# A change to a kernel

A Trainium2 kernel in Tile. Each change is traced through the code before it is run; then its result is given, and at the end why.

## The inputs

From the reference program:

~~~python
kernel_name = 'mk_gnn_resnorm_d1_gnn_r8_36cd62'
_drawn_inputs = setup_inputs
def setup_inputs(seed: int=0):
    np.random.seed(seed)
    _w = jnp.asarray
    def _rec_inputs():
        import jax
        import jax.numpy as jnp
        _gk = jax.random.key(seed)
        x = -0.000202 + 1 * jax.random.normal(jax.random.fold_in(_gk, 1), (12500, 128), jnp.float32)
        _s = jax.random.randint(jax.random.fold_in(_gk, 2), (100000,), 0, 12500, jnp.int32)
        _d = jax.random.randint(jax.random.fold_in(_gk, 3), (100000,), 0, 12500, jnp.int32)
        _loop = jnp.arange(12500, dtype=jnp.int32)
        src = jnp.concatenate([_s, _d, _loop])
        dst = jnp.concatenate([_d, _s, _loop])
        _o = jnp.argsort(dst, stable=True)
        src = src[_o]
        dst = dst[_o]
        edge_attr_128 = -4.21973e-05 + 0.999841 * jax.random.normal(jax.random.fold_in(_gk, 11), (212500, 128), jnp.float32)
        return (x, src, dst, edge_attr_128)
    x, src, dst, edge_attr_128 = _rec_inputs()
    def _L0_gnn_setup():
        import jax, jax.numpy as jnp
        import numpy as np
        NUM_HEADS = 8
        BN_EPS = 1e-05
        ATTN_EPS = 1e-06
        key = jax.random.key(seed)
        N, E, D = (6250, 75000, 128)
        ks = jax.random.split(key, 7)
        s = 1.0 / np.sqrt(D).astype(np.float32)
        return {'x': jax.random.normal(ks[0], (N, D), jnp.float32), 'edge_attr': jax.random.normal(ks[1], (E, D), jnp.float32), 'WQ': jax.random.normal(ks[2], (D, D), jnp.float32) * s, 'WK': jax.random.normal(ks[3], (D, D), jnp.float32) * s, 'WV': jax.random.normal(ks[4], (D, D), jnp.float32) * s, 'WE': jax.random.normal(ks[5], (D, D), jnp.float32) * s, 'bn_gamma': jnp.ones((D,), jnp.float32), 'bn_beta': jnp.zeros((D,), jnp.float32), 'edge_index': jax.random.randint(ks[6], (2, E), 0, N, dtype=jnp.int32)}
    _L0_gnn_all = _L0_gnn_setup()
    _L0_gnn_in = {k: v for k, v in _L0_gnn_all.items() if k in ('WQ', 'WK', 'WV', 'WE', 'bn_gamma', 'bn_beta')}
    del _L0_gnn_all
    return {'x': x, 'src': src, 'dst': dst, 'edge_attr_128': edge_attr_128, 'L0_gnn_WQ': _L0_gnn_in['WQ'], 'L0_gnn_WK': _L0_gnn_in['WK'], 'L0_gnn_WV': _L0_gnn_in['WV'], 'L0_gnn_WE': _L0_gnn_in['WE'], 'L0_gnn_bn_gamma': _L0_gnn_in['bn_gamma'], 'L0_gnn_bn_beta': _L0_gnn_in['bn_beta']}
def setup_inputs(seed=0):
    import zlib
    import numpy as np
    out = dict(_drawn_inputs(seed))
    spreads = {'L0_gnn_bn_gamma': (1.0, 0.2), 'L0_gnn_bn_beta': (0.0, 0.1)}
    factors = {}
    for name, (base, spread) in spreads.items():
        noise = np.random.default_rng([zlib.crc32(name.encode()), seed]).standard_normal(out[name].shape)
        drawn = base * np.exp(spread * noise) if base else spread * noise
        out[name] = jnp.asarray(drawn.astype(out[name].dtype))
    for name, factor in factors.items():
        out[name] = (out[name] * factor).astype(out[name].dtype)
    return out
~~~

## The kernel

This version passes the check below.

~~~python
from contextlib import ExitStack
import concourse.bass as bass
import concourse.tile as tile
from concourse import mybir
from concourse.bass import ds
from concourse._compat import with_exitstack
F32 = mybir.dt.float32
BF16 = mybir.dt.bfloat16
I32 = mybir.dt.int32
AF = mybir.ActivationFunctionType
OP = mybir.AluOpType
AX = mybir.AxisListType
ET = mybir.EngineType
P = 128
H = 8
DH = 16
W = P + H
G = 8
CH = 512
NSLOT = 9
NX = 8
EARLY = 4
RUN = 27
ROWS = 8
FIRST_ROW = 5
ROW_LAG = 3
LAST = [5]
def plan(N, T):
    last = list(LAST)
    n, r = divmod(T - sum(last), G)
    assert n > 1
    if r == 1:
        last[0] += 1
    sizes = [G] * n + [r] * (r > 1) + last
    starts = [sum(sizes[:g]) for g in range(len(sizes))]
    cuts = list(range(0, N - 64, CH)) + [N - 64, N]
    due = {}
    thr = [0.0] * len(sizes)
    for j, c in enumerate(cuts[1:]):
        need = (c + (64 if c < N - CH else 24)) * T
        g = next((g for g, t in enumerate(starts) if t * N >= need), None)
        if g is not None:
            due.setdefault(g, []).append(j)
            thr[g] = float(c)
    return sizes, starts, cuts, due, thr
def row_groups(sizes):
    span = P // ROWS + ROW_LAG
    return list(range(max(FIRST_ROW + span, NX), sizes.count(G), P // ROWS))
@with_exitstack
def gnn_kernel(
    ctx: ExitStack,
    tc: tile.TileContext,
    x: bass.AP,
    xT: bass.AP,
    src: bass.AP,
    rsrc: bass.AP,
    dst: bass.AP,
    dstb: bass.AP,
    eaT: bass.AP,
    wq: bass.AP,
    wk: bass.AP,
    wv: bass.AP,
    we: bass.AP,
    gamma: bass.AP,
    beta: bass.AP,
    thr: bass.AP,
    out: bass.AP,
    slow_only: bool = False,
):
    nc = tc.nc
    N, D = out.shape
    T = src.shape[1]
    NG = dstb.shape[1]
    sizes, starts, cuts, due, _ = plan(N, T)
    NCH = len(cuts) - 1
    assert D == P and NG == len(sizes)
    ctx.enter_context(tc.manual_schedule())
    consts = ctx.enter_context(tc.tile_pool(name="consts", bufs=1))
    dram = ctx.enter_context(tc.tile_pool(name="dram", bufs=1, space=bass.MemoryType.DRAM))
    rows = ctx.enter_context(tc.tile_pool(name="rows", bufs=1))
    lps = ExitStack()
    wp = lps.enter_context(tc.tile_pool(name="work", bufs=2))
    psp = lps.enter_context(tc.tile_pool(name="psum", bufs=1, space=bass.MemoryType.PSUM))
    kvd = dram.tile([N, 2 * P], F32, name="kvd")
    nxg = min(NX, sum(k == G for k in sizes))
    srcs = consts.tile([P, T], I32, name="srcs")
    nc.scalar.dma_start(srcs[:, :nxg * G], src[:, :nxg * G])
    w_kv = consts.tile([P, 2 * P], F32, name="w_kv")
    nc.sync.dma_start(w_kv[:, :P], wk)
    nc.sync.dma_start(w_kv[:, P:], wv)
    hx = consts.tile([P, N + P], F32, name="hx")
    cut = min(RUN * G, sizes.count(G) * G)
    loaded = [0]
    def load_xT(upto):
        while loaded[0] < min(upto, N):
            c = loaded[0]
            n = min(512 if c < 1024 else 1024, N - c)
            nc.sync.dma_start(hx[:, c:c + n], xT[:, c:c + n])
            loaded[0] += n
    load_xT(1024)
    base_i = consts.tile([P, NG], I32, name="base_i")
    rel_i = consts.tile([P, T], I32, name="rel_i")
    rel = rel_i.bitcast(F32)
    w_q = consts.tile([P, P], F32, name="w_q")
    w_e = consts.tile([P, P], F32, name="w_e")
    gb = consts.tile([P, 2], F32, name="gb")
    def load_rest():
        nc.scalar.dma_start(base_i, bass.AP(tensor=dstb.tensor, offset=dstb.offset, ap=[[0, P], [1, NG]]))
        nc.scalar.dma_start(rel_i[:, :cut], dst[:, :cut])
        nc.scalar.dma_start(row_ids, rsrc)
        nc.scalar.dma_start(w_q, wq)
        nc.scalar.dma_start(w_e, we)
        nc.scalar.dma_start(srcs[:, nxg * G:cut], src[:, nxg * G:cut])
    def load_last():
        nc.scalar.dma_start(rel_i[:, cut:], dst[:, cut:])
        nc.scalar.dma_start(srcs[:, cut:], src[:, cut:])
        nc.scalar.dma_start(gb[:, 0:1], gamma)
        nc.scalar.dma_start(gb[:, 1:2], beta)
    io_i = wp.tile([P, 4, P], I32, name="xt", bufs=2)[:, 0, :]
    nc.gpsimd.iota(io_i, pattern=[[1, P]], base=0, channel_multiplier=0)
    pi_i = consts.tile([P, 1], I32, name="pi_i")
    nc.gpsimd.iota(pi_i, pattern=[[0, 1]], base=0, channel_multiplier=1)
    iota = consts.tile([P, P], F32, name="iota")
    nc.vector.tensor_copy(iota, io_i)
    piota = consts.tile([P, 1], F32, name="piota")
    nc.vector.tensor_copy(piota, pi_i)
    ident = consts.tile([P, P], F32, name="ident")
    nc.vector.tensor_scalar(ident, iota, piota, None, op0=OP.is_equal)
    ident_b = consts.tile([P, P], BF16, name="ident_b")
    nc.vector.tensor_copy(ident_b, ident)
    cent = consts.tile([P, P], F32, name="cent")
    nc.vector.tensor_scalar(cent, ident, -1.0 / P, None, op0=OP.add)
    ones = consts.tile([P, 1], F32, name="ones")
    nc.vector.memset(ones, 1.0)
    eps = consts.tile([P, 1], F32, name="eps")
    nc.vector.memset(eps, 1e-5)
    nc.vector.memset(hx[:, N:], 0.0)
    stats = consts.tile([P, NCH, 6], F32, name="stats")
    KV, XG, SLOT, PAIR = {}, {}, {}, {}
    free = list(range(NSLOT))
    pending = list(range(nxg, NG))
    table = [False]
    def slot(i):
        return rows.tile([P, 2 * G * P], F32, name=f"slot{i}")
    def kv_view(g, t):
        SLOT[g] = t[0]
        v = t[1].rearrange("p (g d) -> p g d", d=2 * P)
        KV[g] = lambda a, b, c, n=P: (v[:, a:b, c:c + n] if g not in by_row or b < G else
                                      by_row[g][:, :, c:c + n])
    def gather(out, table, e):
        nc.gpsimd.indirect_dma_start(out=out, out_offset=None, in_=table,
                                     in_offset=bass.IndirectOffsetOnAxis(ap=srcs[:, e:e + 1], axis=0))
    by_row = {g: None for g in row_groups(sizes)}
    fill = {}
    for k, g in enumerate(by_row):
        for i in range(P // ROWS):
            fill[g - ROW_LAG - P // ROWS + i] = (g, k, i)
    row_ids = consts.tile([P // ROWS, len(by_row) * ROWS], I32, name="row_ids")
    def parts(g, a, b):
        return [(a, b - 1), (b - 1, b)] if g in by_row and b == G else [(a, b)]
    def fetch_rows(g, k, i):
        if i == 0:
            by_row[g] = rows.tile([P, 1, 2 * P], F32, name="byrow", bufs=2)
        _, ids = nc.values_load_multi_w_load_instructions(
            row_ids[i:i + 1, k * ROWS:(k + 1) * ROWS], engines=(ET.SP,), min_val=0, max_val=N - 1,
            skip_runtime_bounds_check_because="node ids")
        for p, r in enumerate(ids, i * ROWS):
            nc.sync.dma_start(by_row[g][p:p + 1, 0, :], kvd[ds(r, 1), :])
    def load_kv():
        while free and pending and table[0]:
            g = pending.pop(0)
            i = free.pop(0)
            kv_view(g, (i, slot(i)))
            for j in range(sizes[g] - (g in by_row)):
                gather(KV[g](j, j + 1, 0, 2 * P).rearrange("p a d -> p (a d)"), kvd, starts[g] + j)
    for g in range(nxg):
        if g % 2 == 0:
            PAIR[g // 2] = free.pop(0)
            t = slot(PAIR[g // 2])
        XG[g] = t[:, (g % 2) * G * P:(g % 2 + 1) * G * P].rearrange("p (g d) -> p g d", d=P)
        for j in range(G):
            gather(XG[g][:, j, :], x, g * G + j)
    turn = [0]
    def evac(o, i, act=None):
        turn[0] += 1
        if act or (act is None and turn[0] % 2):
            nc.scalar.activation(o, i, AF.Copy)
        else:
            nc.vector.tensor_copy(o, i)
    def wide():
        t = psp.tile([P, 4, P], F32, name=("ps_e", "ps_q")[turn[0] % 2], bufs=2)
        return t.rearrange("p (a b) d -> p a (b d)", b=2)
    def turned():
        return psp.tile([P, 4, P], F32, name="ps_t", bufs=2)
    XT = {}
    def turn_x(g, a, act=None):
        XT[g, a] = wp.tile([P, 4, P], F32, name="xt", bufs=2)
        ps = turned()
        for j in range(4):
            nc.tensor.transpose(ps[:, j, :], XG[g][:, a + j, :], ident)
        evac(XT[g, a], ps, act)
    def project(g, a, ps_kv, act=None):
        for c in (0, 2):
            ps = ps_kv()
            for j in (0, 1):
                nc.tensor.matmul(ps[:, j, :], XT[g, a][:, c + j, :], w_kv, start=True, stop=True)
            evac(KV[g](a + c, a + c + 2, 0, 2 * P), ps, act)
        if a and (g % 2 or g == nxg - 1):
            free.append(PAIR[g // 2])
            load_kv()
    def within(f, g):
        if 0 <= g < NG:
            f(g)
    runs = []
    for g, k in enumerate(sizes):
        if runs and runs[-1][2] == k and runs[-1][1] - runs[-1][0] < RUN:
            runs[-1][1] = g + 1
        else:
            runs.append([g, g + 1, k])
    def vw(a, r):
        return a[:, starts[r[0]]:starts[r[0]] + (r[1] - r[0]) * r[2]].rearrange("p (g k) -> p g k", k=r[2])
    def bc(a, r):
        return a[:, r[0]:r[1], None].to_broadcast([P, r[1] - r[0], r[2]])
    base_f = consts.tile([P, NG], F32, name="base_f")
    lim = consts.tile([P, NG], F32, name="lim")
    keep = consts.tile([P, NG], F32, name="keep")
    carry = consts.tile([P, NG], F32, name="carry")
    def locate():
        nc.vector.tensor_copy(base_f, base_i)
        nc.vector.tensor_sub(lim[:, :NG - 1], base_f[:, 1:], base_f[:, :NG - 1])
        nc.vector.memset(lim[:, NG - 1:], float(P))
        nc.vector.tensor_scalar(keep, lim, piota, None, op0=OP.is_gt)
        nc.vector.tensor_scalar(carry, lim, piota, None, op0=OP.is_equal)
        nc.vector.tensor_scalar(lim, lim, float(P - 1), None, op0=OP.min)
    def place(r):
        nc.vector.tensor_copy(vw(rel, r), vw(rel_i, r))
        nc.vector.tensor_tensor(vw(rel, r), vw(rel, r), bc(base_f, r), op=OP.subtract)
    mv = consts.tile([P, 2], F32, name="mv")
    ab = consts.tile([P, 2], F32, name="ab")
    def norm_factors():
        nc.vector.bn_aggr(mv, stats)
        nc.scalar.activation(ab[:, 0:1], mv[:, 1:2], AF.Sqrt, bias=eps)
        nc.vector.reciprocal(ab[:, 0:1], ab[:, 0:1])
        nc.vector.tensor_mul(ab[:, 0:1], ab[:, 0:1], gb[:, 0:1])
        nc.vector.tensor_mul(ab[:, 1:2], ab[:, 0:1], mv[:, 0:1])
        nc.vector.tensor_sub(ab[:, 1:2], gb[:, 1:2], ab[:, 1:2])
    def shift_tiles():
        t = rows.tile([P, 4, 2 * P], F32, name="t", bufs=4)
        shift3, rows3 = t[:, 0, :65], t[:65, 1, :P // 2].bitcast(BF16)
        nc.vector.memset(rows3, 0.0)
        nc.vector.memset(shift3, 0.0)
        for r in (0, 32, 64):
            nc.vector.memset(rows3[r:r + 1, :], 1.0)
        return rows3, shift3
    warm = consts.tile([P, 1], F32, name="warm")
    bad = consts.tile([P, len(runs) + 1], F32, name="bad")
    bad_i = consts.tile([1, 1], I32, name="bad_i")
    def check(i):
        if i < len(runs):
            tmp = wp.tile([P, 4, P], F32, name="xt", bufs=2).rearrange("p a b -> p (a b)")[:, :RUN * G] \
                .rearrange("p (g k) -> p g k", k=G)
            r = runs[i]
            v = tmp[:, :r[1] - r[0], :r[2]]
            nc.vector.tensor_tensor(v, vw(rel, r), bc(lim, r), op=OP.is_gt)
            nc.vector.scalar_tensor_tensor(v, vw(rel, r), 0.0, v, op0=OP.is_lt, op1=OP.add,
                                           accum_out=bad[:, i:i + 1])
        elif i == len(runs):
            t, thr_s = (wp.tile([P, 4, P], F32, name="xt", bufs=2).rearrange("p a b -> p (a b)")[0:1, :NG]
                        for _ in range(2))
            assert NG <= 4 * P
            nc.sync.dma_start(thr_s, thr)
            nc.vector.memset(bad[:, i:], 0.0)
            nc.vector.tensor_tensor(t, base_f[0:1, :], thr_s, op=OP.is_lt)
            nc.vector.tensor_reduce(bad[0:1, i:], t, axis=AX.X, op=OP.add)
        elif i == len(runs) + 1:
            t = wp.tile([P, 1], F32, name="bad1", bufs=1)
            nc.vector.tensor_reduce(t, bad, axis=AX.X, op=OP.add)
            if slow_only:
                nc.vector.memset(t, 1.0)
            ps = psp.tile([P, P], F32, name="ps_m", bufs=1)
            nc.tensor.matmul(ps[0:1, 0:1], t, ones, start=True, stop=True)
            nc.vector.tensor_copy(bad_i, ps[0:1, 0:1])
    B4 = 4 * P
    NY = -(-N // B4)
    XR = {}
    todo = list(range(NY))
    def width(i):
        return min(B4, N - i * B4)
    def load_x():
        t = slot(free.pop(0))
        for k in range(4):
            if todo:
                i = todo.pop(0)
                XR[i] = t[:, k * B4:(k + 1) * B4]
                nc.sync.dma_start(XR[i][:, :width(i)], xT[:, i * B4:i * B4 + width(i)])
    EA, OH, OT, Q3, XW, BASE, MSG, QE, EH, OS, AT, AGG, OB = ({} for _ in range(13))
    def nt(g):
        return sizes[g]
    def halves(g):
        n = nt(g)
        return [(0, min(4, n))] + ([(4, n)] if n > 4 else [])
    def load(g):
        n = nt(g)
        EA[g] = wp.tile([P, G, P], F32, name="ea", bufs=3)
        nc.sync.dma_start(EA[g][:, :n, :].rearrange("p a b -> p (a b)"),
                          eaT[:, starts[g] * P:(starts[g] + n) * P])
    def project_main(g):
        half = [rows.tile([P, 4, 2 * P], F32, name="t", bufs=4) for _ in range(2)]
        KV[g] = lambda a, b, c, n=P: half[a // 4][:, a % 4:a % 4 + b - a, c:c + n]
        turn_x(g, 0, True)
        turn_x(g, 4, True)
        yield
        for a in (0, 4):
            project(g, a, lambda: turned().rearrange("p (a b) d -> p a (b d)", b=2), True)
            yield
    def q_window(g):
        b = nc.values_load(base_i[0:1, g:g + 1], engines=(ET.Activation,), min_val=0, max_val=N,
                           skip_runtime_bounds_check_because="a node id")
        BASE[g] = b
        XW[g] = wp.tile([P, P], F32, name="xw", bufs=4)
        nc.scalar.activation(XW[g], hx[:, ds(b, P)], AF.Copy)
    def onehot(g):
        n = nt(g)
        OB[g] = wp.tile([P, G, P], BF16, name="ob", bufs=2)
        nc.vector.tensor_tensor(OB[g][:, :n, :], iota[:, None, :].to_broadcast([P, n, P]),
                                rel[:, starts[g]:starts[g] + n, None].to_broadcast([P, n, P]), op=OP.is_equal)
    def transposes(g):
        n = nt(g)
        OT[g] = wp.tile([P, G, P], BF16, name="ot", bufs=2)
        ps = psp.tile([P, G, P], BF16, name="ps_t", bufs=2)
        for j in range(n):
            nc.tensor.transpose(ps[:, j, :], OB[g][:, j, :], ident_b)
        nc.scalar.activation(OT[g][:, :n, :], ps[:, :n, :], AF.Copy)
    def widen(g):
        n = nt(g)
        OH[g] = wp.tile([P, G, P], F32, name="oh", bufs=2)
        nc.scalar.activation(OH[g][:, :n, :], OB[g][:, :n, :], AF.Copy)
    PQ, QR = {}, {}
    def q_mm(g):
        PQ[g] = psp.tile([P, P], F32, name="ps_m", bufs=1)
        nc.tensor.matmul(PQ[g], XW[g], w_q, start=True, stop=True)
    def q_hi(g):
        Q3[g] = wp.tile([P, 3, P], BF16, name="q3", bufs=2)
        nc.scalar.activation(Q3[g][:, 0, :], PQ[g], AF.Copy, scale=0.25)
    def q_mid(g):
        QR[g] = wp.tile([P, P], F32, name="qr", bufs=1)
        nc.vector.scalar_tensor_tensor(QR[g], PQ[g], 0.25, Q3[g][:, 0, :], op0=OP.mult, op1=OP.subtract)
        nc.scalar.activation(Q3[g][:, 1, :], QR[g], AF.Copy)
    def q_lo(g):
        nc.vector.tensor_sub(Q3[g][:, 2, :], QR[g], Q3[g][:, 1, :])
    def ehqe(g):
        steps = project_main(g) if g < nxg and g not in SLOT else iter(())
        next(steps, None)
        if g:
            within(q_mm, g + 1)
            within(q_hi, g + 1)
        QE[g], EH[g] = [], []
        for i, (a, b) in enumerate(halves(g)):
            if i:
                yield
            next(steps, None)
            eh = psp.tile([P, 4, P], F32, name="ps_e", bufs=2)
            qe = psp.tile([P, 4, P], F32, name="ps_q", bufs=2)
            for j in range(a, b):
                for k in range(3):
                    nc.tensor.matmul(qe[:, j - a, :], OT[g][:, j, :], Q3[g][:, k, :],
                                     start=(k == 0), stop=(k == 2))
            for j in range(a, b):
                nc.tensor.matmul(eh[:, j - a, :], EA[g][:, j, :], w_e, start=True, stop=True)
            QE[g].append(qe)
            EH[g].append(eh)
    PR, SS, RZ = {}, {}, {}
    def products(g):
        PR[g] = wp.tile([P, G, P], F32, name="p", bufs=1)
        for i, (a, b) in enumerate(halves(g)):
            for c, d in parts(g, a, b):
                nc.vector.tensor_tensor(PR[g][:, c:d, :], KV[g](c, d, 0), QE[g][i][:, c - a:d - a, :], op=OP.mult)
        for i, (a, b) in enumerate(halves(g)):
            nc.vector.tensor_tensor(PR[g][:, a:b, :], PR[g][:, a:b, :], EH[g][i][:, :b - a, :], op=OP.mult)
    def scores(g):
        n = nt(g)
        SS[g] = wp.tile([P, G, H], F32, name="s", bufs=1)
        nc.vector.tensor_reduce(SS[g][:, :n, :], PR[g][:, :n, :].rearrange("p t (h d) -> p t h d", d=DH),
                                axis=AX.X, op=OP.add)
    def clip_exp(g):
        n = nt(g)
        nc.vector.tensor_scalar(SS[g][:, :n, :], SS[g][:, :n, :], 5.0, -5.0, op0=OP.min, op1=OP.max)
        MSG[g] = wp.tile([P, G, W], F32, name="msg", bufs=1)
        nc.scalar.activation(MSG[g][:, :n, P:], SS[g][:, :n, :], AF.Exp)
        if g == NG - 1:
            nc.scalar.activation(warm, eps, AF.Sqrt)
    def message(g):
        for a, b in (halves(g) if g < nxg and g not in SLOT else parts(g, 0, sizes[g])):
            nc.vector.tensor_tensor(
                MSG[g][:, a:b, :P].rearrange("p t (h d) -> p t h d", d=DH),
                KV[g](a, b, P).rearrange("p t (h d) -> p t h d", d=DH),
                MSG[g][:, a:b, P:, None].to_broadcast([P, b - a, H, DH]), op=OP.mult)
        if g in SLOT:
            free.append(SLOT[g])
            load_kv()
    def gather_sum(g):
        n = nt(g)
        AGG[g] = psp.tile([P, W], F32, name="ps_a", bufs=1)
        for j in range(n):
            if g and j == n - 1:
                nc.tensor.matmul(AGG[g][0:1, :], carry[:, g - 1:g], OS[g - 1], start=False, stop=False)
            nc.tensor.matmul(AGG[g], OH[g][:, j, :], MSG[g][:, j, :], start=(j == 0), stop=(j == n - 1))
    def sums_out(g):
        OS[g] = wp.tile([P, W], F32, name="os", bufs=2)
        nc.scalar.activation(OS[g], AGG[g], AF.Copy)
    def denom(g):
        RZ[g] = wp.tile([P, H], F32, name="rz", bufs=2)
        nc.vector.tensor_scalar(RZ[g], OS[g][:, P:], 1e-6, None, op0=OP.add)
    def recip(g):
        nc.vector.reciprocal(RZ[g], RZ[g])
    def attn(g):
        AT[g] = wp.tile([P, P], F32, name="at", bufs=1)
        nc.vector.scalar_tensor_tensor(
            AT[g].rearrange("p (h d) -> p h d", d=DH), OS[g][:, :P].rearrange("p (h d) -> p h d", d=DH),
            keep[:, g:g + 1], RZ[g][:, :, None].to_broadcast([P, H, DH]), op0=OP.mult, op1=OP.mult)
    def add_x(g):
        ps = psp.tile([P, P], F32, name="ps_m", bufs=1)
        nc.tensor.matmul(ps, AT[g], ident, start=True, stop=False)
        nc.tensor.matmul(ps, ident, XW[g], start=False, stop=True)
        nc.scalar.activation(hx[:, ds(BASE[g], P)], ps, AF.Copy)
    def bn_part(j):
        nc.vector.bn_stats(stats[:, j, :], hx[:, cuts[j]:cuts[j + 1]])
    NB = -(-N // P)
    def table_rows(b):
        t = rows.tile([P, 4, 2 * P], F32, name="t", bufs=4)
        for q in range(b, min(b + 4, NB), 2):
            ps = wide()
            m = min(2, NB - q)
            for i in range(m):
                n = min(P, N - (q + i) * P)
                nc.tensor.matmul(ps[:n, i, :], hx[:, (q + i) * P:(q + i) * P + n], w_kv, start=True, stop=True)
            fl = min(m, N // P - q)
            if fl:
                evac(t[:, q - b:q - b + fl, :], ps[:, :fl, :])
            if fl < m:
                nc.vector.tensor_copy(t[:n, q - b + fl, :], ps[:n, fl, :])
        full = min(4, N // P - b)
        if full > 0:
            nc.sync.dma_start(kvd[b * P:(b + full) * P, :].rearrange("(c p) d -> p c d", p=P), t[:, :full, :])
        if b + 4 > N // P and N % P:
            r0 = N // P * P
            nc.sync.dma_start(kvd[r0:N, :], t[:N - r0, N // P - b, :])
    NQ = -(-NB // 4)
    early = min(EARLY, nxg)
    piece = {}
    for k in range(2 * early):
        piece.setdefault(3 + k * (NQ - 4) // (2 * early), []).append((k // 2, 4 * (k % 2)))
    steps = [[(locate,)], [(place, runs[0])], [(onehot, 0), (q_window, 0)], [(transposes, 0), (q_mm, 0), (q_hi, 0)],
             [(q_mid, 0)], [(q_lo, 0), (q_window, 1), (onehot, 1)], [(transposes, 1), (q_mm, 1), (q_hi, 1)],
             [(q_mid, 1)], [(q_lo, 1)]]
    first_step = min(NQ // 3, NQ - len(steps))
    for q in range(NQ):
        load_xT((q + 5) * 4 * P)
        if q == 2:
            load_rest()
        for g, a in piece.get(q, []):
            if a == 0:
                i = free.pop(0)
                kv_view(g, (i, slot(i)))
            turn_x(g, a)
        table_rows(4 * q)
        for g, a in piece.get(q, []):
            project(g, a, wide)
        if q == NQ - 4:
            within(load, 0)
        k = q - first_step
        if 0 <= k < len(steps):
            for f, *a in steps[k]:
                f(*a)
    within(q_window, 2)
    table[0] = True
    load_kv()
    within(load, 1)
    within(load, 2)
    widen(0)
    for _ in ehqe(0):
        pass
    done = set()
    first_check, every = NG // 8, max(1, NG // (2 * len(runs) + 4))
    assert first_check + every * (len(runs) + 1) < NG
    for g in range(NG + 1):
        within(load, g + 3)
        if g in fill:
            fetch_rows(*fill[g])
        within(sums_out, g - 1)
        halves_left = ehqe(g + 1) if g + 1 < NG else iter(())
        next(halves_left, None)
        within(products, g)
        within(scores, g)
        within(denom, g - 1)
        within(clip_exp, g)
        for _ in halves_left:
            pass
        within(recip, g - 1)
        within(q_mid, g + 2)
        within(attn, g - 1)
        within(widen, g + 1)
        within(onehot, g + 2)
        within(transposes, g + 2)
        within(q_lo, g + 2)
        within(message, g)
        if g == 2:
            load_last()
        for r in runs[1:]:
            if g == max(0, r[0] - 10):
                place(r)
        if g >= first_check and (g - first_check) % every == 0:
            check((g - first_check) // every)
        while free and todo and not pending:
            load_x()
        within(add_x, g - 1)
        within(q_window, g + 3)
        within(gather_sum, g)
        if g == NG // 2:
            three = shift_tiles()
        if g == NG - 2:
            flag = [nc.values_load(bad_i[0:1, 0:1], min_val=0, max_val=1 << 20,
                                   skip_runtime_bounds_check_because="a count")]
        for j in due.get(g, []):
            bn_part(j)
            done.add(j)
    for j in range(NCH):
        if j not in done:
            bn_part(j)
    norm_factors()
    lps.close()
    with tc.If(flag[0] != 0):
        any_order(tc, N, T, hx, xT, src, dst, eaT, w_q, w_e, kvd, dram, ident, stats, cuts)
        norm_factors()
    fin = ctx.enter_context(tc.tile_pool(name="fin", bufs=3))
    fps = ctx.enter_context(tc.tile_pool(name="fps", bufs=8, space=bass.MemoryType.PSUM))
    Y, PY, V = {}, {}, {}
    pairs = [[i] for i in range(min(2, NY))] + [list(range(i, min(i + 2, NY))) for i in range(2, NY - 1, 2)]
    if pairs[-1][-1] < NY - 1:
        pairs.append([NY - 1])
    if len(pairs[-1]) > 1 and width(NY - 1) < B4:
        pairs[-1:] = [[NY - 2], [NY - 1]]
    def blocks(i):
        n = width(i)
        return [(k, min(P, n - k * P)) for k in range(-(-n // P))]
    rows3, shift3 = three
    nc.vector.tensor_copy(shift3[:, 0:65:32], ab[:, 1:2].to_broadcast([P, 3]))
    row_ps = fps.tile([P, 4, P], F32, name="ps_y", bufs=8)[:65, 0, :]
    nc.tensor.matmul(row_ps, shift3, cent, start=True, stop=True)
    row = fin.tile([65, P], BF16, name="row", bufs=1)
    rest = fin.tile([65, P], F32, name="rest", bufs=1)
    def shift_row():
        nc.vector.tensor_copy(row, row_ps)
        nc.vector.tensor_sub(rest, row_ps, row)
        nc.vector.tensor_copy(row[32:33], rest[32:33])
        nc.vector.tensor_copy(row[64:65], rest[64:65])
        nc.vector.tensor_sub(row[64:65], rest[64:65], row[64:65])
    def residual(i):
        c, n = i * B4, width(i)
        Y[i] = fin.tile([P, B4], F32, name="y", bufs=6)
        y, h = Y[i][:, :n], hx[:, c:c + n]
        if i in on_vector:
            nc.vector.scalar_tensor_tensor(y, h, ab[:, 0:1], XR[i][:, :n], op0=OP.mult, op1=OP.add)
        else:
            eng = nc.gpsimd if i else nc.vector
            eng.tensor_scalar(y, h, ab[:, 0:1], ab[:, 1:2], op0=OP.mult, op1=OP.add)
            eng.tensor_tensor(y, y, XR[i][:, :n], op=OP.add)
        if i == 0:
            shift_row()
    def centred(i):
        PY[i] = fps.tile([P, 4, P], F32, name="ps_y", bufs=8)
        whole = i in on_vector
        if whole:
            nc.tensor.matmul(PY[i], rows3, row[:, None, :].to_broadcast([65, 4, P]), start=True, stop=False)
        for k, m in blocks(i):
            nc.tensor.matmul(PY[i][:m, k, :], Y[i][:, k * P:k * P + m], cent, start=not whole,
                             stop=(k == 3 or not whole))
    def variance(p):
        v = fin.tile([P, 2, 4, 2], F32, name="v", bufs=4)
        V[p[0]] = v
        sq = fin.tile([P, P], F32, name="sq")
        if blocks(p[-1])[-1][1] < P:
            nc.vector.memset(v, 1.0)
        for h, i in enumerate(p):
            if i in by_stats:
                bn = fin.tile([P, 4, 6], F32, name="bn", bufs=2)
                for k in range(4):
                    nc.vector.bn_stats(bn[:, k, :], PY[i][:, k, :])
                for k in range(4):
                    nc.vector.bn_aggr(v[:, h, k, :], bn[:, k, :])
            else:
                for k, m in blocks(i):
                    nc.scalar.activation(sq[:m], PY[i][:m, k, :], AF.Square, scale=P ** -0.5,
                                         accum_out=v[:m, h, k, 1:2])
        nc.scalar.activation(spread(p), spread(p), AF.Sqrt, bias=eps)
    def spread(p):
        nb = len(blocks(p[-1]))
        return V[p[0]][:, :len(p), :nb, 1]
    def scaled(p):
        v = V[p[0]]
        nc.vector.reciprocal(spread(p), spread(p))
        o = fin.tile([P, 2, 4, P], F32, name="o")
        for h, i in enumerate(p):
            bl = blocks(i)
            c, fb = i * B4, sum(m == P for _, m in bl)
            if fb:
                nc.vector.tensor_tensor(o[:, h, :fb, :], PY[i][:, :fb, :],
                                        v[:, h, :fb, 1:2].to_broadcast([P, fb, P]), op=OP.mult)
                nc.sync.dma_start(out[c:c + fb * P, :].rearrange("(c p) d -> p c d", p=P), o[:, h, :fb, :])
            for k, m in bl[fb:]:
                nc.vector.tensor_scalar(o[:m, h, k, :], PY[i][:m, k, :], v[:m, h, k, 1:2], None, op0=OP.mult)
                nc.sync.dma_start(out[c + k * P:c + k * P + m, :], o[:m, h, k, :])
    on_vector = {i for i in range(2, NY, 2) if width(i) == B4}
    by_stats = {i for i in range(5, NY, 8) if width(i) == B4}
    for i in range(len(pairs) + 4):
        for f, k in ((residual, i), (centred, i - 1), (variance, i - 1), (scaled, i - 2)):
            if 0 <= k < len(pairs):
                if f in (residual, centred):
                    for c in pairs[k]:
                        f(c)
                else:
                    f(pairs[k])
def any_order(tc, N, T, hx, xT, src, dst, eaT, w_q, w_e, kvd, dram, ident, stats, cuts):
    nc = tc.nc
    NB = -(-N // P)
    qd = dram.tile([NB * P + P, P], F32, name="qd")
    acc = dram.tile([NB * P + P, W], F32, name="acc")
    with tc.tile_pool(name="ao", bufs=1) as ap, \
            tc.tile_pool(name="ao_ps", bufs=1, space=bass.MemoryType.PSUM) as pp:
        nc.sync.dma_start(hx[:, :N], xT)
        zero = ap.tile([P, W], F32, name="zero")
        nc.vector.memset(zero, 0.0)
        for b in range(NB + 1):
            nc.sync.dma_start(acc[b * P:(b + 1) * P, :], zero)
            qs = ap.tile([P, P], F32, name="qs", bufs=2)
            if b < NB:
                n = min(P, N + P - b * P)
                ps = pp.tile([P, P], F32, name="ps_q", bufs=2)
                nc.tensor.matmul(ps[:n], hx[:, b * P:b * P + n], w_q, start=True, stop=True)
                nc.vector.tensor_copy(qs[:n], ps[:n])
            else:
                nc.vector.memset(qs, 0.0)
            nc.sync.dma_start(qd[b * P:(b + 1) * P, :], qs)
        si = ap.tile([P, 1], I32, name="si")
        di = ap.tile([P, 1], I32, name="di")
        df = ap.tile([P, 1], F32, name="df")
        ea = ap.tile([P, P], F32, name="ea1")
        kv = ap.tile([P, 2 * P], F32, name="kv1")
        qe = ap.tile([P, P], F32, name="qe1")
        ac = ap.tile([P, W], F32, name="ac1")
        sel = ap.tile([P, P], F32, name="sel")
        s = ap.tile([P, H], F32, name="s1")
        msg = ap.tile([P, W], F32, name="msg1")
        with tc.For_i(0, T) as t:
            nc.sync.dma_start(si, src[:, ds(t, 1)])
            nc.sync.dma_start(di, dst[:, ds(t, 1)])
            nc.sync.dma_start(ea, eaT[:, ds(t * P, P)])
            nc.gpsimd.indirect_dma_start(out=kv, out_offset=None, in_=kvd,
                                         in_offset=bass.IndirectOffsetOnAxis(ap=si[:, :1], axis=0))
            nc.gpsimd.indirect_dma_start(out=qe, out_offset=None, in_=qd,
                                         in_offset=bass.IndirectOffsetOnAxis(ap=di[:, :1], axis=0))
            nc.gpsimd.indirect_dma_start(out=ac, out_offset=None, in_=acc,
                                         in_offset=bass.IndirectOffsetOnAxis(ap=di[:, :1], axis=0))
            nc.vector.tensor_copy(df, di)
            dt = pp.tile([P, P], F32, name="ps_d")
            nc.tensor.transpose(dt, df.to_broadcast([P, P]), ident)
            nc.vector.tensor_scalar(sel, dt, df, None, op0=OP.is_equal)
            eh = pp.tile([P, P], F32, name="ps_e1")
            nc.tensor.matmul(eh, ea, w_e, start=True, stop=True)
            nc.vector.scalar_tensor_tensor(qe, qe, 0.25, kv[:, :P], op0=OP.mult, op1=OP.mult)
            nc.vector.tensor_tensor(qe, qe, eh, op=OP.mult)
            nc.vector.tensor_reduce(s, qe.rearrange("p (h d) -> p h d", d=DH), axis=AX.X, op=OP.add)
            nc.vector.tensor_scalar(s, s, 5.0, -5.0, op0=OP.min, op1=OP.max)
            nc.scalar.activation(msg[:, P:], s, AF.Exp)
            nc.vector.tensor_tensor(
                msg[:, :P].rearrange("p (h d) -> p h d", d=DH), kv[:, P:].rearrange("p (h d) -> p h d", d=DH),
                msg[:, P:, None].to_broadcast([P, H, DH]), op=OP.mult)
            sm = pp.tile([P, W], F32, name="ps_s")
            nc.tensor.matmul(sm, sel, msg, start=True, stop=True)
            nc.vector.tensor_add(ac, ac, sm)
            nc.gpsimd.indirect_dma_start(out=acc, out_offset=bass.IndirectOffsetOnAxis(ap=di[:, :1], axis=0),
                                         in_=ac, in_offset=None)
        for b in range(NB):
            n = min(P, N - b * P)
            a = ap.tile([P, W], F32, name="a", bufs=2)
            nc.sync.dma_start(a, acc[b * P:(b + 1) * P, :])
            r = ap.tile([P, H], F32, name="r", bufs=2)
            nc.vector.tensor_scalar(r, a[:, P:], 1e-6, None, op0=OP.add)
            nc.vector.reciprocal(r, r)
            at = ap.tile([P, P], F32, name="at1", bufs=2)
            nc.vector.tensor_tensor(
                at.rearrange("p (h d) -> p h d", d=DH), a[:, :P].rearrange("p (h d) -> p h d", d=DH),
                r[:, :, None].to_broadcast([P, H, DH]), op=OP.mult)
            ps = pp.tile([P, P], F32, name="ps_q", bufs=2)
            nc.tensor.transpose(ps, at, ident)
            nc.vector.tensor_add(hx[:, b * P:b * P + n], hx[:, b * P:b * P + n], ps[:, :n])
        for j in range(len(cuts) - 1):
            nc.vector.bn_stats(stats[:, j, :], hx[:, cuts[j]:cuts[j + 1]])
def lay_out(x, src, dst, edge_attr_128, L0_gnn_WQ, L0_gnn_WK, L0_gnn_WV, L0_gnn_WE, L0_gnn_bn_gamma,
            L0_gnn_bn_beta):
    import numpy as np
    x, src, dst, ea = (np.asarray(a) for a in (x, src, dst, edge_attr_128))
    N, E = x.shape[0], src.shape[0]
    T = -(-E // P)
    sizes, starts, _, _, thr = plan(N, T)
    def tiles(a, fill):
        p = np.full((T * P,), fill, np.int32)
        p[:E] = a
        return np.ascontiguousarray(p.reshape(T, P).T)
    sp = tiles(src, 0)
    rsrc = [sp[:, starts[g] + G - 1].reshape(P // ROWS, ROWS) for g in row_groups(sizes)]
    eaT = np.zeros((P, T * P), np.float32)
    eaT[:, :E] = ea.T
    return {
        "x": np.ascontiguousarray(x),
        "xT": np.ascontiguousarray(x.T),
        "src": sp,
        "rsrc": np.ascontiguousarray(np.concatenate(rsrc, axis=1)),
        "dst": tiles(dst, N),
        "dstb": np.ascontiguousarray(dst[None, [t * P for t in starts]]),
        "eaT": eaT,
        "wq": np.asarray(L0_gnn_WQ), "wk": np.asarray(L0_gnn_WK),
        "wv": np.asarray(L0_gnn_WV), "we": np.asarray(L0_gnn_WE),
        "gamma": np.asarray(L0_gnn_bn_gamma).reshape(P, 1),
        "beta": np.asarray(L0_gnn_bn_beta).reshape(P, 1),
        "thr": np.asarray([thr], np.float32),
    }
def kernel(**inputs):
    import numpy as np
    import concourse.bacc as bacc
    from concourse.bass_utils import run_bass_kernel_spmd
    N = np.asarray(inputs["x"]).shape[0]
    arrays = lay_out(**inputs)
    nc = bacc.Bacc("TRN2", target_bir_lowering=False, num_devices=1)
    args = [nc.dram_tensor(k, a.shape, mybir.dt.from_np(a.dtype), kind="ExternalInput").ap()
            for k, a in arrays.items()]
    args.append(nc.dram_tensor("out", (N, P), F32, kind="ExternalOutput").ap())
    with tile.TileContext(nc) as tc:
        gnn_kernel(tc, *args)
    r = run_bass_kernel_spmd(nc, [arrays], core_ids=[0])
    return r.results[0]["out"]
~~~

## The check

Each version is built for the chip and then run in the instruction-level simulator with its race detector on. The run must end, and the outputs must be finite and agree with the reference within bounds. A version can fail by a data race, a semaphore race, a deadlock, NaN or inf, wrong values, a read of memory that it has not written, or a refusal by the build. The simulator fills memory that was never written with NaN and refuses most reads of bytes that still belong to an earlier tile. Tile gives a tile its slot at its first write; tiles of one tag take their slots in the order in which the code first writes them, while other ready work may be reordered; a deadlock over slots is found when the kernel is built.

## Change 1, to the kernel above

~~~diff
--- before.py
+++ after.py
@@ -21,8 +21,8 @@
 NX = 8
 EARLY = 4
 RUN = 27
-ROWS = 8
-FIRST_ROW = 5
+ROWS = 16
+FIRST_ROW = 7
 ROW_LAG = 3
 LAST = [5]
 def plan(N, T):
@@ -43,9 +43,14 @@
             due.setdefault(g, []).append(j)
             thr[g] = float(c)
     return sizes, starts, cuts, due, thr
+def row_plan(sizes):
+    n = P // ROWS
+    first = max(FIRST_ROW + n + ROW_LAG, NX)
+    sp = [(g, True, g - ROW_LAG - n) for g in range(first, sizes.count(G), n)]
+    act = [(g, False, g - ROW_LAG - 2 * n) for g in range(first + n + n // 2, sizes.count(G), 2 * n)]
+    return sorted(sp + act)
 def row_groups(sizes):
-    span = P // ROWS + ROW_LAG
-    return list(range(max(FIRST_ROW + span, NX), sizes.count(G), P // ROWS))
+    return [g for g, _, _ in row_plan(sizes)]
 @with_exitstack
 def gnn_kernel(
     ctx: ExitStack,
@@ -107,7 +112,6 @@
     def load_rest():
         nc.scalar.dma_start(base_i, bass.AP(tensor=dstb.tensor, offset=dstb.offset, ap=[[0, P], [1, NG]]))
         nc.scalar.dma_start(rel_i[:, :cut], dst[:, :cut])
-        nc.scalar.dma_start(row_ids, rsrc)
         nc.scalar.dma_start(w_q, wq)
         nc.scalar.dma_start(w_e, we)
         nc.scalar.dma_start(srcs[:, nxg * G:cut], src[:, nxg * G:cut])
@@ -151,21 +155,28 @@
         nc.gpsimd.indirect_dma_start(out=out, out_offset=None, in_=table,
                                      in_offset=bass.IndirectOffsetOnAxis(ap=srcs[:, e:e + 1], axis=0))
     by_row = {g: None for g in row_groups(sizes)}
-    fill = {}
-    for k, g in enumerate(by_row):
-        for i in range(P // ROWS):
-            fill[g - ROW_LAG - P // ROWS + i] = (g, k, i)
-    row_ids = consts.tile([P // ROWS, len(by_row) * ROWS], I32, name="row_ids")
+    ids_of = {}
+    sp_fill, act_fill = {}, {}
+    for k, (g, sp, at) in enumerate(row_plan(sizes)):
+        n = ROWS if sp else ROWS // 2
+        for i in range(P // n):
+            (sp_fill if sp else act_fill)[at + i] = (g, k, i)
     def parts(g, a, b):
         return [(a, b - 1), (b - 1, b)] if g in by_row and b == G else [(a, b)]
-    def fetch_rows(g, k, i):
+    def fetch_rows(g, k, i, sp):
+        eng = nc.sync if sp else nc.scalar
+        n = ROWS if sp else ROWS // 2
         if i == 0:
-            by_row[g] = rows.tile([P, 1, 2 * P], F32, name="byrow", bufs=2)
+            by_row[g] = rows.tile([P, 4, 2 * P], F32, name="t", bufs=4)[:, 0:1, :] if sp else \
+                rows.tile([P, 1, 2 * P], F32, name="byrow", bufs=2)
+            ids_of[g] = rows.tile([P // ROWS, ROWS], I32, name="ids" if sp else "aids", bufs=2)
+            eng.dma_start(ids_of[g], rsrc[:, k * ROWS:(k + 1) * ROWS])
+        p0 = i * n
         _, ids = nc.values_load_multi_w_load_instructions(
-            row_ids[i:i + 1, k * ROWS:(k + 1) * ROWS], engines=(ET.SP,), min_val=0, max_val=N - 1,
-            skip_runtime_bounds_check_because="node ids")
-        for p, r in enumerate(ids, i * ROWS):
-            nc.sync.dma_start(by_row[g][p:p + 1, 0, :], kvd[ds(r, 1), :])
+            ids_of[g][p0 // ROWS:p0 // ROWS + 1, p0 % ROWS:p0 % ROWS + n], engines=(ET.SP if sp else ET.Activation,),
+            min_val=0, max_val=N - 1, skip_runtime_bounds_check_because="node ids")
+        for p, r in enumerate(ids, p0):
+            eng.dma_start(by_row[g][p:p + 1, 0, :], kvd[ds(r, 1), :])
     def load_kv():
         while free and pending and table[0]:
             g = pending.pop(0)
@@ -245,7 +256,7 @@
         nc.vector.tensor_mul(ab[:, 1:2], ab[:, 0:1], mv[:, 0:1])
         nc.vector.tensor_sub(ab[:, 1:2], gb[:, 1:2], ab[:, 1:2])
     def shift_tiles():
-        t = rows.tile([P, 4, 2 * P], F32, name="t", bufs=4)
+        t = slot(free.pop(0))[:, :4 * P].rearrange("p (a b) -> p a b", b=P)
         shift3, rows3 = t[:, 0, :65], t[:65, 1, :P // 2].bitcast(BF16)
         nc.vector.memset(rows3, 0.0)
         nc.vector.memset(shift3, 0.0)
@@ -481,12 +492,13 @@
     for _ in ehqe(0):
         pass
     done = set()
+    three = None
     first_check, every = NG // 8, max(1, NG // (2 * len(runs) + 4))
     assert first_check + every * (len(runs) + 1) < NG
     for g in range(NG + 1):
         within(load, g + 3)
-        if g in fill:
-            fetch_rows(*fill[g])
+        if g in sp_fill:
+            fetch_rows(*sp_fill[g], True)
         within(sums_out, g - 1)
         halves_left = ehqe(g + 1) if g + 1 < NG else iter(())
         next(halves_left, None)
@@ -515,8 +527,10 @@
             load_x()
         within(add_x, g - 1)
         within(q_window, g + 3)
+        if g in act_fill:
+            fetch_rows(*act_fill[g], False)
         within(gather_sum, g)
-        if g == NG // 2:
+        if three is None and free and not todo:
             three = shift_tiles()
         if g == NG - 2:
             flag = [nc.values_load(bad_i[0:1, 0:1], min_val=0, max_val=1 << 20,
~~~

### Trace

1. The hunks, in order.
- Constants: `ROWS` 8→16, `FIRST_ROW` 5→7; `P // ROWS` becomes 8.
- `row_plan`: two lists of by-row groups, SP-fetched and ACT-fetched, sorted; `row_groups` follows it, so `rsrc` does too.
- `load_rest`: the `row_ids` DMA is removed.
- `fetch_rows`: `sp_fill`/`act_fill`; SP rows go into tag "t" (bufs 4), ACT rows into "byrow" (bufs 2); new tags "ids", "aids" ([8,16] int32, bufs 2); ACT now loads registers and issues row DMAs.
- `shift_tiles`: takes a slot tile from `free` instead of tag "t".
- Main loop: `three = None`; SP fetch at the top, ACT fetch after `q_window`; new condition for `shift_tiles`.

2. Sizes. T = ceil(212500/128) = 1661; 1661−5 = 1656 = 207×8, r = 0. So 207 groups of 8 and one of 5, NG = 208, nxg = 8, NY = 25.

3. `row_plan`. n = 8, first = max(7+8+3, 8) = 18.
- SP groups: 18, 26, …, 202 (24 groups), at = g−11.
- ACT groups: from 18+8+4 = 30, step 16: 30, 46, …, 206 (12 groups; 30+176 = 206 < 207), at = g−19.
- Can a group be in both? SP groups are 2 mod 8, ACT groups 6 mod 8: disjoint.
- Do fill keys collide? SP: 8 trips each, 7..14, 15..22, …, 191..198. ACT: 16 trips each, 11..26, 27..42, …, 187..202. Both tile without overlap, and all keys lie below 208.
- The last fetch for group g is at trip g−4 in both lists. The first reader is `products(g)` at trip g, so `by_row[g]` is set and complete in program order.

4. Indices. `lay_out` reshapes `sp[:, starts[g] + G - 1]` to (8,16) and concatenates along axis 1, giving [8, 36×16]. Block k follows `row_groups`, which has the order of `enumerate(row_plan(sizes))`, so `rsrc[:, k * ROWS:(k + 1) * ROWS]` belongs to group g. Element [r,c] is the id for partition 16r+c.
- SP, i=0: p0=0, `ids_of[g][0:1, 0:16]`, partitions 0..15. i=7: p0=112, row 7, partitions 112..127.
- ACT, i=0: [0:1, 0:8]; i=1: p0=8, [0:1, 8:16]; i=15: p0=120, [7:8, 8:16], partitions 120..127.
All 128 partitions of `by_row[g][:, 0, :]` are written with 256 columns, each from the matching `kvd` row. `load_kv` skips tile 7 for exactly these groups, and `parts` and `KV` route (7,8) to `by_row[g]`.

5. Who writes "ids"/"aids" before the read? `eng.dma_start(ids_of[g], …)` at i == 0 fills the whole tile; the register load reads the same tile, a read-after-write that Tile tracks. Both sides are int32, so no cast, and a plain copy from SP or ACT is HWDGE. `row_ids` has no remaining use in the code, so its DMA took no needed wait along. Slot reuse: with bufs 2, the ids tile of group g+16 reuses that of group g, whose last register load stands 9 trips earlier on the same engine's stream.

6. Tag "t", bufs 4. `table_rows` tiles die with their `kvd` stores before the loop. `project_main(g)` runs for g = 4..7 (groups 0..3 are in `SLOT`), two tiles each, from `ehqe(g+1)` at trips 3..6; they are released at `message(g)`, trip g.
- Trip 6: halves of 6 and 7 are live, four slots, as before.
- Trip 7: `by_row[18]` needs a fifth allocation; halves of 6 were last read in `message(6)` at trip 6, which precedes it. This is what `FIRST_ROW = 7` secures.
- Trip 15: `by_row[26]` joins `by_row[18]` (live to trip 18). Trip 23: 34 joins 26. At most two are live.
The SP queue may stall at trip 7 on `message(6)`; that needs `EA[6]`, loaded at trip 3, and `kvd` stores, all earlier on SP. No cycle forms. `three` no longer pins a "t" slot.

7. Tag "byrow", bufs 2. Group 30: first write trip 11, last read trip 30. Group 46: 27..46. Group 62: first write trip 43, taking the slot freed by `message(30)`. Group 206: first write 187, slot freed at 174. Each wait points backward in program order.

8. Registers. Does a 16-value load fit on SP, and 8 on ACT beside `BASE`? `BASE[g+3]` is loaded in `q_window` and last used in `add_x` four trips later, so about four or five are live, plus 8 ids: some 13 on ACT, 16 on SP, plus address temporaries for `ds(r, 1)`. The Trainium skill does not say how many registers a sequencer has or how many values one load takes. The point stays open as a build risk; nothing printed shows a limit exceeded.

9. ACT neighbours. Before the fetch: `nc.scalar.activation(XW[g], hx[:, ds(b, P)], AF.Copy)`; after it: `sums_out`. The DMAs read `kvd`, whose stores finish before the loop's readers through tile dependencies, and write disjoint partitions of `by_row[g]`. They share no bytes with either neighbour. The Trainium skill's "DMA: Bandwidth & Descriptors" warns that completion is not in order per issuing engine; here the readers are VectorE instructions on the same tile, for which Tile emits the semaphore waits.

10. `three`. Does `free and not todo` ever hold, and is the slot truly spare? In steady state `message(g)` frees a slot and `load_kv` gives it to group g+9. `message(198)` takes group 207 and empties `pending`. Trips 199..205 each free one slot, and `load_x` takes it: 4×6 = 24 blocks, the 25th at trip 205, where `todo` empties and `free` is empty. Trip 206: `message(206)` appends its slot, `load_x` is skipped, `shift_tiles` pops it. So `three` is set before `rows3, shift3 = three`. The new tile of that tag (bufs 1) waits for the release after `message(206)`, on the same VectorE stream. Slot count: 7 for `XR`, 1 for `three`, 1 for group 207: 9 = `NSLOT`. `pending` is empty, so nothing reclaims it.

11. Shapes in `shift_tiles`. `[:, :512]` as (4,128): `t[:, 0, :65]` is columns 0..64, `t[:65, 1, :64]` is columns 128..191, bitcast to 128 bf16, at byte 512, aligned. They do not overlap; both are fully memset before the matmuls read them. The tile lives in `rows`, which outlasts `lps.close()`.

12. Space. Added: two small tags of 2×64 bytes per partition before padding; removed: `row_ids`. The change in size is small and the sum is skipped.

13. Weighing. No fault follows from the printed lines. The open item is register pressure in step 8, which would appear as a build refusal; a slot deadlock on "t" is excluded by step 6. The riskiest new access is the first DMA into the "t" slot at trip 7, closed by `first = max(FIRST_ROW + n + ROW_LAG, NX)`, which places it after `message(6)`. The version is expected to pass.

Verdict before the run: it passes the check (chance of passing: 77 in 100).

### Result

The version passed the check. It also gave the right result on a Trainium2 chip.

## Why change 1 passed

A near version deadlocked:

~~~text
DeadlockException: Deadlock detected!
Tile slot3_1857 (needed by I-1860, InstDMACopy from kernel.py::155) is waiting for a slot of tag 'slot3' (without tag= or offset=, a tile's tag is its name) of pool 'rows' (bufs=1); all of that tag's slots are held by slot3_252.
Tile t_1612 (needed by I-1672, InstActivation from kernel.py::198) is waiting for a slot of tag 't' (without tag= or offset=, a tile's tag is its name) of pool 'rows' (bufs=4); all of that tag's slots are held by t_1403, t_1404, t_1557, t_1611.
[cut]
~~~

From that version to this one:

~~~diff
--- before.py
+++ after.py
@@ -23,5 +23,5 @@
 RUN = 27
 ROWS = 16
-FIRST_ROW = 5
+FIRST_ROW = 7
 ROW_LAG = 3
 LAST = [5]
~~~

Tag "t" (bufs 4) now also holds the SP by-row tile, first written in `fetch_rows` at trip g − `ROW_LAG` − 8. The line `first = max(FIRST_ROW + n + ROW_LAG, NX)` makes the first such write fall at trip `FIRST_ROW`.

`project_main` takes two "t" tiles for each of groups 4..7, written at trips 3..6 and released by `message(g)` at trip g. With `FIRST_ROW = 7`, only the two halves of group 7 are live, so `by_row[18]` finds a slot.

With 5, `by_row[16]` takes a slot at trip 5 and keeps it until `message(16)`. In that trip group 5's two halves and group 6's first half fill the tag. Group 6's second half, likely t_1612 (I-1672, an activation, matching `evac`), waits on t_1403, t_1404, t_1557, t_1611. Group 5's halves free at `message(5)`, which the code writes after `project(6, 4)` and, on VectorE, after `q_lo(7)`; `q_lo(7)` reads the ScalarE copy in `q_mid(7)`, which is written behind the waiting `evac`, and `tc.manual_schedule()` makes ScalarE and VectorE keep the written order. The message is cut, so the closing edge is likely, not shown. The slot3 wait is likely a consequence.

The rule comes from the code and the message: under `tc.manual_schedule()`, live tiles of a tag may not exceed bufs where the release that would free a slot depends on work written behind the waiting write on the same engine. The old `FIRST_ROW = 5` was safe because its tile used "byrow". The near version's build gave no program.

The trace in hindsight. Step 6 decided it: it counted four live "t" tiles at trip 6 and placed the first by-row write at trip 7, after `message(6)`; the near version's deadlock confirms that `FIRST_ROW = 7` is the guard.

Step 9's "after it: `sums_out`" holds: `gather_sum` runs on TensorE, so the next ScalarE work is the following trip's `sums_out`.

Step 8 left the register count open, resting on nothing printed; the build and the correct chip result settle that 16 ids on SP and 8 on ACT beside `BASE` fit. Step 10's count (slots freed at 199..205, `three` at 206) recounts correctly.

To carry over. When a long-lived tile is moved into a tag that short-lived tiles already fill, count the live tiles of that tag trip by trip from the first write to the releasing read, and check the constant that sets the first write against the last trip on which all bufs are taken.
